# A change to a kernel

A Trainium2 kernel in raw Bass. Each change is traced through the code before it is run; then its result is given, and at the end why.

## The inputs

From the reference program:

~~~python
kernel_name = 'mk_adaln_attn_ffn_d1_seqx_r8_a2a8ef'
~~~

The reference program's inputs, by name, type and shape:

~~~text
x: float32 [64, 32, 512]
itok_B_0_15: int32 [64]
itok_B_2_6: int32 [64]
L0_cond_weights: float32 [16, 32, 32]
L0_attn_qkv_w: float32 [12288, 512]
L0_attn_out_w: float32 [512, 4096]
L0_attn_gate_w: float32 [4096, 512]
L0_attn_norm_w: float32 [4096]
L0_cond2_W_gate: float32 [1376, 512]
L0_cond2_W_up: float32 [1376, 512]
L0_cond2_W_down: float32 [512, 1376]
L0_cond2_A_gate: float32 [1, 16, 16, 512]
L0_cond2_B_gate: float32 [1, 16, 1376, 16]
L0_cond2_A_up: float32 [1, 16, 16, 512]
L0_cond2_B_up: float32 [1, 16, 1376, 16]
L0_cond2_A_down: float32 [1, 16, 16, 1376]
L0_cond2_B_down: float32 [1, 16, 512, 16]
L0_ffn_weight_real: float32 [512, 512]
L0_ffn_bias: float32 [512]
~~~

## The kernel

This version passes the check below. Parts that the changes do not touch are left out, as marked.

~~~python
from contextlib import ExitStack
import numpy as np
import concourse.bass as bass
from concourse import mybir
F32 = mybir.dt.float32
F32R = mybir.dt.float32r
I32 = mybir.dt.int32
U32 = mybir.dt.uint32
ALU = mybir.AluOpType
ACT = mybir.ActivationFunctionType
P = 128
BATCH, SEQ, HID = 64, 32, 512
TOK = BATCH * SEQ
KH = HID // P
NT = 512
NC = TOK // NT
TILES = TOK // P
TPC = NT // P
BPC = NT // SEQ
HEADS, D = 32, 128
CONDS, RANK = 16, 16
RK = CONDS * RANK // P
F = 1376
FC = -(-F // P)
EPS = 1e-5
HD = HEADS * D
UNITS = HEADS * NC
FUNITS = FC * NC
Q, K, G, O = range(4)
FOUT = KH + RK
GB = P // RANK
GT = GB * SEQ
NG = TOK // GT
GPC = NT // GT
LAST = UNITS - NC
FW_AT = [0, 512, 1024, 1536, 1792]
# ... lines 37 to 42 stand in the diff
        def sem(name):
            return ctx.enter_context(nc.semaphore(name))
        def sb(name, shape, dt=F32, scope=ctx):
            return scope.enter_context(nc.sbuf_tensor(name, shape, dt))
# ... lines 47 to 53 stand in the diff
        sq_acc = sb("sq_acc", [P, TOK])
        const = sb("const", [P, 4 + GB])
        cidx = sb("cidx", [P, TILES], I32)
        lidx = sb("lidx", [P, BATCH], I32)
        lidxf = sb("lidxf", [P, BATCH])
        lmask = sb("lmask", [P, RK, BATCH])
        ridx = sb("ridx", [P, NG], I32)
        fidx = sb("fidx", [P, 2, NG], U32)
        fstep = sb("fstep", [P, NG], U32)
        aidx = sb("aidx", [P, NG], U32)
        ones = sb("ones", [P, P])
        ident = sb("ident", [P, P])
        bias_sb = sb("bias_sb", [P, KH])
        alpha = sb("alpha", [P, KH])
        att = ExitStack()
        v_hi = sb("v_hi", [P, KH, 2 * D], F32R, att)
        v_lo = sb("v_lo", [P, KH, 2 * D], F32R, att)
        raw_v = sb("raw_v", [P, KH, 2 * D], F32, att)
        raw = sb("raw", [P, 4, HID], F32, att)
        w_hi, w_lo = [None, None], [None, None]
# ... lines 74 to 80 stand in the diff
        qt = sb("qt", [P, NT], F32, att)
        kt = sb("kt", [P, NT], F32, att)
# ... lines 83 to 95 stand in the diff
        agt = td[:, 1, :].rearrange("p (b n) -> p b n", b=2)
        bdw = sb("bdw", [P, RK, HID])
# ... lines 98 to 115 stand in the diff
        ld_w = [sem(f"ld_w{p}") for p in range(4)]
        ld_v = sem("ld_v")
        ld_m = [sem(f"ld_m{p}") for p in range(2)]
        idx_done, mixw_zero, mixw_done = sem("idx_done"), sem("mixw_zero"), sem("mixw_done")
        mix_done, mix_hi, mix_lo = sem("mix_done"), sem("mix_hi"), sem("mix_lo")
        acc_zero = sem("acc_zero")
# ... lines 122 to 124 left out
        q_sil, k_sil, v_sil, g_tanh, sq_done = sem("q_sil"), sem("k_sil"), sem("v_sil"), sem("g_tanh"), sem("sq_done")
        s_masked, t1_done, goh_done, go_done = sem("s_masked"), sem("t1_done"), sem("goh_done"), sem("go_done")
        sq_added, out_acc = sem("sq_added"), sem("out_acc")
        ld_xt = [sem(f"ld_xt{c}") for c in range(NC)]
        ld_ag = [sem(f"ld_ag{n}") for n in range(2)]
        lidxf_done, lmask_done, ridx_done = sem("lidxf_done"), sem("lmask_done"), sem("ridx_done")
        fidx_done, fidx_seen, at_done, at_copied = sem("fidx_done"), sem("fidx_seen"), sem("at_done"), sem("at_copied")
        ss_done, ms_done, rec_done, rstd_done = sem("ss_done"), sem("ms_done"), sem("rec_done"), sem("rstd_done")
        nrm_done, x1_done, x1_hi, x1_lo = sem("nrm_done"), sem("x1_done"), sem("x1_hi"), sem("x1_lo")
# ... lines 134 to 136 left out
        fh_done, fl_done = sem("fh_done"), sem("fl_done")
        fg_done, fu_done, fo_done = sem("fg_done"), sem("fu_done"), sem("fo_done")
        fg_sil, fact_done, fah_done, fal_done, f_acc = sem("fg_sil"), sem("fact_done"), sem("fah_done"), sem("fal_done"), sem("f_acc")
        ld_bd, ld_lt = sem("ld_bd"), sem("ld_lt")
        sgn_done, abs_done, asum_done, alpha_done = sem("sgn_done"), sem("abs_done"), sem("asum_done"), sem("alpha_done")
# ... lines 142 to 151 stand in the diff
            pe.matmul(dst, w_h, x_l, start=False, stop=False)
            return pe.matmul(dst, w_l, x_h, start=False, stop=last)
        block = ctx.enter_context(nc.Block())
        @block.sync
        def _(sp):
            sp.dma_start(cidx[:, :], cond_idx).then_inc(ld_small, 16)
            sp.dma_start(const[:, :], consts).then_inc(ld_small, 16)
            def load_x(c):
# ... lines 160 to 169 stand in the diff
            sp.dma_start(ridx[:, :], rank_idx).then_inc(ld_late, 16)
            sp.dma_start(bias_sb[:, :], bias).then_inc(ld_late, 16)
            sp.dma_start(ident[:, :], eye).then_inc(ld_late, 16)
            def load_head(n):
                for p in range(4):
                    sp.wait_ge(wl_done, 4 * n + p - 3)
# ... lines 176 to 178 left out
            with sp.Fori(1, HEADS // 2) as m:
                sp.wait_ge(vl_done, 2 * m)
                sp.dma_start(raw_v[:, :, :], v_w[bass.ds(m, 1)].rearrange("a p k n -> p (a k) n")
                             ).then_inc(ld_v, 16)
                load_head(2 * m)
# ... lines 184 to 190 stand in the diff
                             ).then_inc(ld_f[p], 16)
            sp.dma_start(bdw[:, :, :], bdown_w).then_inc(ld_bd, 16)
            sp.dma_start(lin_tt[:, :, :], lin_t).then_inc(ld_lt, 16)
            with sp.Fori(1, FC) as f:
                for p in range(4):
                    sp.wait_ge(fl_done, 4 * f + p - 3)
# ... lines 197 to 199 left out
            for n in range(NC * KH):
                c, o = n // KH, n % KH
                sp.wait_ge(res_done, n + 1)
                sp.dma_start(out[o, :, ck(c)], res[:, n % 4, :]).then_inc(stored[n % 4], 16)
            for r in range(4):
                sp.wait_ge(stored[r], 16 * NC * KH // 4)
        @block.gpsimd
# ... lines 207 to 213 stand in the diff
            pool.memset(sq_acc[:, :], 0.0).then_inc(acc_zero, 1)
            def load_misc(n, par):
                pool.dma_start(mb[:, par, :], misc[bass.ds(n, 1)].rearrange("a p n -> p (a n)")
                               ).then_inc(ld_m[par], 16)
# ... lines 218 to 224 stand in the diff
                    load_misc(2 * m + par, par)
            def gather_a(g):
                if g >= 2:
                    pool.wait_ge(at_done, g - 1)
                pool.indirect_dma_start(ag[:, g % 2, :], None, a_w,
                                        bass.IndirectOffsetOnAxis(ap=aidx[:, g:g + 1], axis=0)
                                        ).then_inc(ld_ag[g % 2], 16)
            def gather_fb(par):
                for g in range(NG):
                    pool.indirect_dma_start(fb[par][:, g, :], None, b_w,
                                            bass.IndirectOffsetOnAxis(ap=fidx[:, par, g:g + 1], axis=0)
                                            ).then_inc(ld_fb[par], 16)
            def split_x1(c):
                pool.wait_ge(x1_hi, c + 1)
                pool.tensor_tensor(hx_lo[:, :, ck(c)], acc[:, :, ck(c)], hx_hi[:, :, ck(c)].bitcast(F32),
                                   ALU.subtract).then_inc(x1_lo, 1)
            pool.wait_ge(ridx_done, 3)
            pool.wait_ge(out_acc, 4 * LAST)
            pool.memset(fstep[:, :], 2 * CONDS * RANK).then_inc(fidx_done, 1)
            gather_a(0)
# ... lines 245 to 262 stand in the diff
                                   ).then_inc(fidx_done, 1)
                pool.wait_ge(fidx_done, 2 * m + par)
                pool.sem_inc(fidx_seen, 1)
                gather_fb(par)
            pool.wait_ge(fidx_done, 1)
            with pool.Fori(1, FC // 2) as m:
                next_fb(m, 0)
                next_fb(m, 1)
# ... lines 271 to 287 stand in the diff
                               hx_hi[:, k, ck(c)], hx_lo[:, k, ck(c)], k == 0, k == KH - 1)
                mm.then_inc(done, 1)
            def project_v(c, half):
                for t in range(2 * half, 2 * half + 2):
                    at = col(c * TPC + t)
                    for k in range(KH):
                        mm = three(pe, bank_v[:, col(t % 2, 2 * D)], hx_hi[:, k, at], hx_lo[:, k, at],
                                   v_hi[:, k, :], v_lo[:, k, :], k == 0, k == KH - 1)
                mm.then_inc(v_done, 1)
            def attend(u, v, par, c):
# ... lines 298 to 301 left out
                for t in range(TPC):
                    mm = pe.matmul(bank_o[:, col(t)], vt[:, c * TPC + t, col(par)], sm[:, col(t)],
                                   start=True, stop=True)
                mm.then_inc(o_done, 1)
            def project_out(u, par, n):
                g = 4 * u + n
                if n == 0:
                    pe.wait_ge(go_done, u + 1)
                if not isinstance(g, int) or g > 1:
                    pe.wait_ge(out_acc, g - 1)
                three(pe, bank_out[n % 2][:, :], w_hi[par][:, O, col(n)], w_lo[par][:, O, col(n)],
                      go_hi[:, :], go_lo[:, :], True, True).then_inc(out_done, 1)
            def unit(i, j):
# ... lines 315 to 345 left out
                wait(pe, s_masked, u)
                for t in range(TPC):
                    mm = pe.matmul(bank_s[:, col(t)], kt[:, col(t)], qt[:, col(t)], start=True, stop=True)
                mm.then_inc(s_done, 1)
# ... lines 350 to 357 stand in the diff
                    unit(i, j)
            def sum_squares(c):
                pe.wait_ge(sq_added, LAST + c + 1)
                wait(pe, ms_done, c)
                pe.matmul(bank_v[:, :], ones[:, :], sq_acc[:, ck(c)], start=True, stop=True
                          ).then_inc(ss_done, 1)
            pe.wait_ge(ones_set, 1)
            for j in range(2, 8):
                unit(HEADS // 2 - 1, j)
# ... lines 367 to 375 stand in the diff
                for m in range(2):
                    for k in range(KH):
                        mm = pe.transpose(banks[m][:, col(k)], ag[:, g % 2, col(KH * m + k)], ident[:, :])
                mm.then_inc(at_done, 1)
# ... lines 380 to 388 stand in the diff
                pe.wait_ge(x1_done, g // GPC + 1)
                if g >= 2:
# ... lines 391 to 403 stand in the diff
                                   lt[:, part, col(GPC * c + g, GT)], start=False, stop=(g == GPC - 1))
                mm.then_inc(done, 1)
            def funit(i, j, front=True):
                u, c, par, f = 8 * i + j, j % 4, j // 4 % 2, 2 * i + j // 4
                bpar, bf = (j - 1) // 4 % 2, 2 * i + (j - 1) // 4
                def downs(ns):
                    for n in ns:
                        g = FOUT * (u - 1) + n
                        if n == 0:
                            pe.wait_ge(fal_done, u)
                            if (j - 1) % 4 == 0:
                                pe.wait_ge(fl_done, 4 * bf + 4)
# ... lines 416 to 425 stand in the diff
                    wait(pe, fg_sil, u)
                    up_or_gate(par, 0, c, bank_q, fg_done)
                if j > 0:
                    downs(range(3))
                if front:
                    if c == 0:
                        pe.wait_ge(fl_done, 4 * f + 2)
                    wait(pe, fact_done, u)
                    up_or_gate(par, 1, c, bank_k, fu_done)
# ... lines 435 to 458 stand in the diff
                    n = KH * c + o
                    if n >= 4:
                        pe.wait_ge(res_act, n - 3)
                    for k in range(KH):
                        pe.matmul(banks[4 + n % 4][:, :], sgn[:, k, col(o)], y_hi[:, c % 2, k, :],
                                  start=(k == 0), stop=False)
# ... lines 465 to 484 stand in the diff
            def head_hi(n, p, par):
                act.wait_ge(ld_w[p], 16 * n + 16)
                act.activation(w_hi[par][:, p, :], raw[:, p, :], ACT.Copy).then_inc(wh_done, 1)
            def v_hi_half(m, half):
                if half == 0:
# ... lines 490 to 504 stand in the diff
                               bank_v[:, :].rearrange("p (t n) -> p t n", t=2), ACT.Silu).then_inc(v_sil, 1)
            def square(u):
# ... lines 507 to 513 stand in the diff
                act.wait_ge(q_done, u + 1)
                act.activation(qt[:, :], bank_q[:, :], ACT.Silu).then_inc(q_sil, 1)
                if j > 0:
                    square(u - 1)
                if ahead:
# ... lines 519 to 524 stand in the diff
                act.activation(kt[:, :], bank_k[:, :], ACT.Silu).then_inc(k_sil, 1)
# ... lines 526 to 532 stand in the diff
                    unit(i, j)
            def root(c):
                act.wait_ge(rec_done, c + 1)
                act.activation(sq_acc[:, ck(c)], sq_acc[:, ck(c)], ACT.Sqrt).then_inc(rstd_done, 1)
            def x1_his(c):
                act.wait_ge(x1_done, c + 1)
                act.activation(hx_hi[:, :, ck(c)], acc[:, :, ck(c)], ACT.Copy).then_inc(x1_hi, 1)
            def copy_at(g):
                act.wait_ge(at_done, g + 1)
                if g >= 2:
                    act.wait_ge(rank_done, g - 1)
# ... lines 544 to 569 stand in the diff
                wait(act, fact_done, u)
                act.activation(sg, bank_q[:, :], ACT.Silu).then_inc(fg_sil, 1)
                if ahead:
                    ffn_hi(f + 1, c, 1 - par)
                act.wait_ge(fact_done, u + 1)
                act.activation(fa_hi[:, :], ft, ACT.Copy).then_inc(fah_done, 1)
            for p in range(4):
                ffn_hi(0, p, 0)
            funit(0, 0)
            funit(0, 1)
            with act.Fori(0, FC // 2 - 1) as i:
                for j in range(2, 10):
# ... lines 582 to 593 stand in the diff
                    act.wait_ge(y_done, n + 1)
                    if c >= 2 and o == 0:
                        act.wait_ge(lin_done, KH * (c - 1))
                    act.activation(y_hi[:, c % 2, o, :], acc[:, o, ck(c)], ACT.Copy).then_inc(yh_done, 1)
            y_his(0)
            for c in range(NC):
# ... lines 600 to 611 left out
        def _(dve):
# ... lines 613 to 615 left out
            dve.memset(mixw[:, :, :], 0.0).then_inc(mixw_zero, 1)
            def head_lo(n, p, par):
                dve.wait_ge(wh_done, 4 * n + p + 1)
                dve.tensor_tensor(w_lo[par][:, p, :], raw[:, p, :], w_hi[par][:, p, :].bitcast(F32),
                                  ALU.subtract).then_inc(wl_done, 1)
            def v_lo_half(m, half):
                dve.wait_ge(vh_done, 2 * m + half + 1)
# ... lines 623 to 657 stand in the diff
                                  bank_s[:, :].rearrange("p (t n) -> p t n", t=TPC),
                                  mb[:, par, 0:P].unsqueeze(1).to_broadcast([P, TPC, P]),
                                  ALU.mult).then_inc(s_masked, 1)
            def gate_o(u, par, c):
                dve.wait_ge(g_tanh, u + 1)
                dve.wait_ge(sq_done, u + 1)
                dve.scalar_tensor_tensor(out=t1[:, :], in0=tg[:, :], scalar=1.0, in1=bank_o[:, :],
                                         op0=ALU.add, op1=ALU.mult).then_inc(t1_done, 1)
# ... lines 666 to 669 left out
                dve.scalar_tensor_tensor(out=go_lo[:, :], in0=t1[:, :], scalar=mb[:, par, P:P + 1],
                                         in1=go_hi[:, :].bitcast(F32), op0=ALU.mult, op1=ALU.subtract
                                         ).then_inc(go_done, 1)
                dve.tensor_tensor(sq_acc[:, ck(c)], sq_acc[:, ck(c)], sq[:, :], ALU.add
                                  ).then_inc(sq_added, 1)
            def add_out(u, c, n):
# ... lines 676 to 686 stand in the diff
                        v_lo_half(m + 1, c)
                if j > 0:
                    add_out(u - 1, bc, 0)
                    add_out(u - 1, bc, 1)
                if c == 0:
                    dve.wait_ge(ld_m[par], 16 * (i + j // 8) + 16)
                mask_s(u, par)
# ... lines 694 to 702 stand in the diff
            def mean(c):
                at = sq_acc[:, ck(c)]
                dve.wait_ge(ss_done, c + 1)
                dve.tensor_scalar(at, bank_v[:, :], 4.0 / HD, EPS, ALU.mult, ALU.add).then_inc(ms_done, 1)
                dve.wait_ge(ms_done, c + 1)
                dve.reciprocal(at, at).then_inc(rec_done, 1)
            def norm(c):
                at = acc[:, :, ck(c)]
                dve.wait_ge(rstd_done, c + 1)
                dve.tensor_tensor(at, at, sq_acc[:, ck(c)].unsqueeze(1).to_broadcast([P, KH, NT]),
# ... lines 713 to 745 stand in the diff
                dve.wait_ge(fo_done, FOUT * u + n + 1)
                dst = acc[:, n, ck(c)] if n < KH else td[:, n - KH, ck(c)]
                dve.tensor_tensor(dst, dst, bank_f[(FOUT * j + n) % 4][:, :], ALU.add).then_inc(f_acc, 1)
            def funit(i, j, front=True, ahead=True):
                u, c, par, f = 8 * i + j, j % 4, j // 4 % 2, 2 * i + j // 4
                if j > 0:
                    for n in range(3):
                        add_down(u - 1, j - 1, n)
                if ahead:
                    ffn_lo(f + 1, c, 1 - par)
                if j > 0:
                    for n in range(3, FOUT):
                        add_down(u - 1, j - 1, n)
                if front:
                    dve.wait_ge(fu_done, u + 1)
                    dve.wait_ge(fg_sil, u + 1)
                    dve.tensor_tensor(ft, sg, bank_k[:, :], ALU.mult).then_inc(fact_done, 1)
                    dve.wait_ge(fah_done, u + 1)
                    dve.tensor_tensor(fa_lo[:, :], ft, fa_hi[:, :].bitcast(F32), ALU.subtract
                                      ).then_inc(fal_done, 1)
            for p in range(4):
                ffn_lo(0, p, 0)
            funit(0, 0)
            dve.wait_ge(facc_zero, 1 + NC)
            funit(0, 1)
# ... lines 771 to 801 stand in the diff
                for o in range(KH):
# ... lines 803 to 805 left out
                    dve.tensor_tensor(r, r, hx_hi[:, o, ck(c)].bitcast(F32), ALU.add).then_inc(res_a, 1)
                    dve.wait_ge(res_a, n + 1)
                    dve.tensor_tensor(r, r, hx_lo[:, o, ck(c)].bitcast(F32), ALU.add).then_inc(res_done, 1)
# ... lines 809 to 819 left out
def kernel(**inputs):
# ... lines 821 to 825 left out
    def chunked(w):
        return np.asarray(w).reshape(-1, KH, P).transpose(2, 1, 0)
# ... lines 828 to 835 left out
    norm = np.asarray(inputs["L0_attn_norm_w"]).reshape(HEADS, D, 1)
# ... lines 837 to 851 left out
    a_w = np.concatenate([np.asarray(inputs[n])[0].reshape(CONDS * RANK, HID)
                          for n in ("L0_cond2_A_gate", "L0_cond2_A_up")], 1)
    bdown = np.asarray(inputs["L0_cond2_B_down"])[0].transpose(0, 2, 1).reshape(RK, P, HID).transpose(1, 0, 2)
    lin = np.asarray(inputs["L0_ffn_weight_real"])
    rows = np.arange(P)
    consts = np.stack([rows % SEQ, rows // RANK, rows // RANK + P // RANK, rows % RANK]
# ... lines 858 to 864 stand in the diff
        consts=consts, eye=np.eye(P, dtype=np.float32),
        cond_w=np.asarray(inputs["L0_cond_weights"]).reshape(CONDS * SEQ, SEQ),
        head_w=head_w, v_w=v_w, misc=misc, a_w=a_w, ffn_w=ffn_w, b_w=b_w, bdown_w=bdown,
        lin_t=chunked(lin),
        bias=np.asarray(inputs["L0_ffn_bias"]).reshape(KH, P).T,
# ... lines 870 to 879 left out
~~~

## The check

Each version is built for the chip and then run in the instruction-level simulator with its race detector on. The run must end, and the outputs must be finite and agree with the reference within bounds. A version can fail by a data race, a semaphore race, a deadlock, NaN or inf, wrong values, a read of memory that it has not written, or a refusal by the build. The simulator fills memory that was never written with NaN and refuses most reads of bytes that still belong to an earlier tile.

## Change 1, to the kernel above

~~~diff
--- before.py
+++ after.py
@@ -37,6 +37,10 @@
 def wait(eng, sem, value):
     if not isinstance(value, int) or value > 0:
         eng.wait_ge(sem, value)
+def ck(c):
+    return slice(c * NT, (c + 1) * NT)
+def col(n, w=P):
+    return slice(n * w, (n + 1) * w)
 def build(nc, x_tok, x_t, cond_idx, lora_idx, rank_idx, consts, eye, cond_w, head_w, v_w, misc, a_w,
           ffn_w, b_w, bdown_w, lin_t, bias, out):
     with ExitStack() as ctx:
@@ -47,7 +51,9 @@
         banks = [ctx.enter_context(nc.psum_tensor(f"bank{n}", [P, NT], F32)) for n in range(8)]
         bank_q, bank_k, bank_g, bank_v, bank_s, bank_o, bank_x0, bank_x1 = banks
         bank_out = [bank_x0, bank_x1]
+        bank_rank = [bank_s, bank_g]
         bank_f = [bank_s, bank_o, bank_x0, bank_x1]
+        bank_bd = [bank_g, bank_v]
         acc = sb("acc", [P, KH, TOK])
         hx_hi = sb("hx_hi", [P, KH, TOK], F32R)
         hx_lo = sb("hx_lo", [P, KH, TOK], F32R)
@@ -74,7 +80,8 @@
         w_hi[0] = sb("w_hi0", [P, 4, HID], F32R, att)
         w_lo[0] = sb("w_lo0", [P, 4, HID], F32R, att)
         mixw = sb("mixw", [P, TILES, P], F32, att)
-        gath = sb("gath", [P, TILES, 2 * SEQ], F32, att)
+        gath = sb("gath", [P, TILES, SEQ], F32, att)
+        sm = sb("sm", [P, NT], F32, att)
         w_hi[1] = sb("w_hi1", [P, 4, HID], F32R, att)
         w_lo[1] = sb("w_lo1", [P, 4, HID], F32R, att)
         mb = sb("mb", [P, 2, P + 1], F32, att)
@@ -83,13 +90,13 @@
         vt = sb("vt", [P, TILES, 2 * D], F32, att)
         tg = sb("tg", [P, NT], F32, att)
         sq = sb("sq", [P, NT], F32, att)
-        sm = sb("sm", [P, NT], F32, att)
         t1 = sb("t1", [P, NT], F32, att)
         go_hi = sb("go_hi", [P, NT], F32R, att)
         go_lo = sb("go_lo", [P, NT], F32R, att)
         gidx = sb("gidx", [P, TILES], U32, att)
         att.close()
         lt = sb("lt", [P, 4, TOK])
+        x_c = [lt[:, c, :].rearrange("p (k n) -> p k n", k=KH) for c in range(NC)]
         fb = [lt[:, 2 + par, :].rearrange("p (g n) -> p g n", g=NG) for par in range(2)]
         td = sb("td", [P, RK, TOK])
         ag = td[:, 0, :].rearrange("p (b n) -> p b n", b=2)
@@ -98,18 +105,20 @@
         lin_tt = sb("lin_tt", [P, KH, HID])
         ffn = ExitStack()
         fraw = sb("fraw", [P, FW_AT[-1]], F32, ffn)
-        fw_hi = sb("fw_hi", [P, 2, FW_AT[-1]], F32R, ffn)
-        fw_lo = sb("fw_lo", [P, 2, FW_AT[-1]], F32R, ffn)
         fa_hi = sb("fa_hi", [P, NT], F32R, ffn)
         fa_lo = sb("fa_lo", [P, NT], F32R, ffn)
+        fw_hi, fw_lo = [], []
+        for par in range(2):
+            fw_hi.append(sb(f"fw_hi{par}", [P, FW_AT[-1]], F32R, ffn))
+            fw_lo.append(sb(f"fw_lo{par}", [P, FW_AT[-1]], F32R, ffn))
         sg = sq_acc[:, 0:NT]
         ft = sq_acc[:, NT:2 * NT]
         ffn.close()
-        sgn = sb("sgn", [P, KH, HID], F32R)
         y_hi = sb("y_hi", [P, 2, KH, NT], F32R)
         y_lo = sb("y_lo", [P, 2, KH, NT], F32R)
+        sgn = sb("sgn", [P, KH, HID], F32R)
         res = lt[:, 0, :].rearrange("p (r n) -> p r n", r=4)
-        absw = lt[:, 1, :].rearrange("p (k n) -> p k n", k=KH)
+        absw = [fraw[:, col(k, HID)] for k in range(KH - 1)] + [sq_acc[:, 2 * NT:2 * NT + HID]]
         ld_small, ones_set, ld_late = sem("ld_small"), sem("ones_set"), sem("ld_late")
         ld_gath = [sem(f"ld_gath{c}") for c in range(NC)]
         ld_x = [sem(f"ld_x{c}") for c in range(NC)]
@@ -142,10 +151,8 @@
         td_masked, bd_done, y_done, yh_done, yl_done = sem("td_masked"), sem("bd_done"), sem("y_done"), sem("yh_done"), sem("yl_done")
         lin_done, res_act, res_a, res_done = sem("lin_done"), sem("res_act"), sem("res_a"), sem("res_done")
         stored = [sem(f"stored{r}") for r in range(4)]
-        def ck(c):
-            return slice(c * NT, (c + 1) * NT)
-        def col(n, w=P):
-            return slice(n * w, (n + 1) * w)
+        def bank_mix(n):
+            return banks[n] if n < KH else [bank_o, bank_x0, bank_x1][(n - KH) % 3]
         x_tiles = acc[:, :, :].rearrange("p k (a n) -> p (k a) n", n=HID)
         def three(pe, dst, w_h, w_l, x_h, x_l, first, last):
             pe.matmul(dst, w_h, x_h, start=first, stop=False)
@@ -160,10 +167,10 @@
                 at = slice(c * TPC, (c + 1) * TPC)
                 sp.dma_start(x_tiles[:, at, :], x_tok[:, at, :]).then_inc(ld_x[c], 16)
             load_x(0)
-            load_x(1)
             sp.dma_start(raw_v[:, :, :], v_w[0]).then_inc(ld_v, 16)
             for p in range(4):
                 sp.dma_start(raw[:, p, :], head_w[0, p]).then_inc(ld_w[p], 16)
+            load_x(1)
             load_x(2)
             load_x(3)
             sp.dma_start(lidx[:, :], lora_idx).then_inc(ld_late, 16)
@@ -184,7 +191,7 @@
                 load_head(2 * m + 1)
             sp.wait_ge(out_acc, 4 * LAST)
             for c in range(NC):
-                sp.dma_start(lt[:, :, ck(c)], x_t[:, :, ck(c)]).then_inc(ld_xt[c], 16)
+                sp.dma_start(lt[:, c, :], x_t[:, c, :]).then_inc(ld_xt[c], 16)
             sp.wait_ge(out_acc, 4 * UNITS)
             for p in range(4):
                 sp.dma_start(fraw[:, FW_AT[p]:FW_AT[p + 1]], ffn_w[0, :, FW_AT[p]:FW_AT[p + 1]]
@@ -207,7 +214,7 @@
         def _(pool):
             pool.wait_ge(idx_done, 1)
             for t in range(TILES):
-                pool.indirect_dma_start(gath[:, t, 0:SEQ], None, cond_w,
+                pool.indirect_dma_start(gath[:, t, :], None, cond_w,
                                         bass.IndirectOffsetOnAxis(ap=gidx[:, t:t + 1], axis=0)
                                         ).then_inc(ld_gath[t // TPC], 16)
             pool.memset(ones[:, :], 1.0).then_inc(ones_set, 1)
@@ -218,7 +225,8 @@
             load_misc(0, 0)
             load_misc(1, 1)
             pool.wait_ge(mix_done, NC * KH)
-            pool.memset(acc[:, :, :], 0.0).then_inc(acc_zero, 1)
+            for c in range(NC):
+                pool.memset(acc[:, :, ck(c)], 0.0).then_inc(acc_zero, 1)
             with pool.Fori(1, HEADS // 2) as m:
                 for par in range(2):
                     pool.wait_ge(go_done, 8 * m - 4 + 4 * par)
@@ -245,18 +253,18 @@
             gather_a(1)
             for c in range(NC):
                 if c == NC - 1:
-                    pool.wait_ge(x1_done, NC)
+                    pool.wait_ge(x1_done, NC - 1)
                     gather_fb(0)
                 split_x1(c)
                 if c < NC - 1:
                     gather_a(2 * c + 2)
                     gather_a(2 * c + 3)
-            gather_fb(1)
             pool.wait_ge(x1_lo, NC)
             for c in range(NC):
                 pool.wait_ge(rank_done, GPC * (c + 1))
                 pool.memset(acc[:, :, ck(c)], 0.0).then_inc(facc_zero, 1)
             pool.memset(td[:, :, :], 0.0).then_inc(facc_zero, 1)
+            gather_fb(1)
             def next_fb(m, par):
                 pool.wait_ge(fu_done, 8 * m - 4 + 4 * par)
                 pool.tensor_tensor(fidx[:, par, :], fidx[:, par, :], fstep[:, :], ALU.add
@@ -271,17 +279,17 @@
             next_fb(FC // 2, 0)
         @block.tensor
         def _(pe):
-            for n in range(NC * KH):
-                c, k = n // KH, n % KH
-                if k == 0:
-                    pe.wait_ge(ld_x[c], 16)
-                    pe.wait_ge(mixw_done, 4 * (c + 1))
-                if n >= 8:
-                    pe.wait_ge(mix_lo, n - 7)
-                for t in range(TPC):
-                    mm = pe.matmul(banks[n % 8][:, col(t)], x_tiles[:, c * TPC + t, col(k)],
-                                   mixw[:, c * TPC + t, :], start=True, stop=True)
-                mm.then_inc(mix_done, 1)
+            def mix(c):
+                pe.wait_ge(ld_x[c], 16)
+                pe.wait_ge(mixw_done, 4 * (c + 1))
+                for k in range(KH):
+                    n = KH * c + k
+                    if n > KH + 2:
+                        pe.wait_ge(mix_lo, n - 2)
+                    for t in range(TPC):
+                        mm = pe.matmul(bank_mix(n)[:, col(t)], x_tiles[:, c * TPC + t, col(k)],
+                                       mixw[:, c * TPC + t, :], start=True, stop=True)
+                    mm.then_inc(mix_done, 1)
             def project(par, part, c, dst, done):
                 for k in range(KH):
                     mm = three(pe, dst[:, :], w_hi[par][:, part, col(k)], w_lo[par][:, part, col(k)],
@@ -350,8 +358,12 @@
                 if j > 0:
                     project_out(u - 1, bpar, 2)
                     project_out(u - 1, bpar, 3)
+            mix(0)
+            pe.wait_ge(mix_lo, KH)
+            unit(0, 0)
+            for c in range(1, NC):
+                mix(c)
             pe.wait_ge(mix_lo, NC * KH)
-            unit(0, 0)
             unit(0, 1)
             with pe.Fori(0, HEADS // 2 - 1) as i:
                 for j in range(2, 10):
@@ -367,9 +379,6 @@
                 if j >= 5:
                     sum_squares(j - 5)
             attend(UNITS - 1, 4 * (HEADS // 2), 1, NC - 1)
-            for n in range(4):
-                project_out(UNITS - 1, 1, n)
-            sum_squares(NC - 1)
             def transpose_a(g):
                 pe.wait_ge(ld_ag[g % 2], 16 * (g // 2) + 16)
                 wait(pe, at_copied, 2 * g)
@@ -380,9 +389,14 @@
             pe.wait_ge(q_sil, UNITS)
             pe.wait_ge(k_sil, UNITS)
             pe.wait_ge(ld_late, 64)
-            pe.wait_ge(go_done, UNITS)
             transpose_a(0)
+            pe.wait_ge(s_masked, UNITS)
+            pe.wait_ge(g_tanh, UNITS)
             for g in range(NG):
+                if g == 2:
+                    for n in range(4):
+                        project_out(UNITS - 1, 1, n)
+                    sum_squares(NC - 1)
                 if g + 1 < NG:
                     transpose_a(g + 1)
                 pe.wait_ge(at_copied, 2 * g + 2)
@@ -391,13 +405,13 @@
                     pe.wait_ge(rank_masked, g - 1)
                 for m in range(2):
                     for k in range(KH):
-                        mm = pe.matmul(banks[4 + g % 2][:, col(m, GT)], agt[:, g % 2, col(KH * m + k)],
+                        mm = pe.matmul(bank_rank[g % 2][:, col(m, GT)], agt[:, g % 2, col(KH * m + k)],
                                        acc[:, k, col(g, GT)], start=(k == 0), stop=(k == KH - 1))
                 mm.then_inc(rank_done, 1)
             def up_or_gate(par, part, c, dst, done):
                 for k in range(KH):
                     at = slice(FW_AT[part] + k * P, FW_AT[part] + (k + 1) * P)
-                    three(pe, dst[:, :], fw_hi[:, par, at], fw_lo[:, par, at],
+                    three(pe, dst[:, :], fw_hi[par][:, at], fw_lo[par][:, at],
                           hx_hi[:, k, ck(c)], hx_lo[:, k, ck(c)], k == 0, False)
                 for g in range(GPC):
                     mm = pe.matmul(dst[:, col(g, GT)], fb[par][:, GPC * c + g, col(part)],
@@ -416,10 +430,12 @@
                         if not isinstance(g, int) or g > 3:
                             pe.wait_ge(f_acc, g - 3)
                         at = slice(FW_AT[2] + n * P, FW_AT[2] + (n + 1) * P)
-                        three(pe, bank_f[(FOUT * (j - 1) + n) % 4][:, :], fw_hi[:, bpar, at],
-                              fw_lo[:, bpar, at], fa_hi[:, :], fa_lo[:, :], True, True
+                        three(pe, bank_f[(FOUT * (j - 1) + n) % 4][:, :], fw_hi[bpar][:, at],
+                              fw_lo[bpar][:, at], fa_hi[:, :], fa_lo[:, :], True, True
                               ).then_inc(fo_done, 1)
                 if front:
+                    if isinstance(i, int) and i == 0:
+                        pe.wait_ge(x1_lo, c + 1)
                     if c == 0:
                         pe.wait_ge(fl_done, 4 * f + 1)
                         pe.wait_ge(ld_fb[par], 16 * NG * (i + j // 8) + 16 * NG)
@@ -435,24 +451,37 @@
                 if j > 0:
                     downs(range(3, FOUT))
             pe.wait_ge(rank_masked, NG)
-            pe.wait_ge(x1_lo, NC)
             funit(0, 0)
             funit(0, 1)
+            pe.wait_ge(x1_lo, NC)
             with pe.Fori(0, FC // 2 - 1) as i:
                 for j in range(2, 10):
                     funit(i, j)
-            for j in range(2, 13):
-                funit(FC // 2 - 1, j, front=j < 12)
             def bdown(c):
                 pe.wait_ge(td_masked, c + 1)
                 for o in range(KH):
                     n = KH * c + o
-                    if n >= 4:
-                        pe.wait_ge(y_done, n - 3)
+                    if n >= 2:
+                        pe.wait_ge(y_done, n - 1)
                     for r in range(RK):
-                        mm = pe.matmul(banks[n % 4][:, :], bdw[:, r, col(o)], td[:, r, ck(c)],
+                        mm = pe.matmul(bank_bd[n % 2][:, :], bdw[:, r, col(o)], td[:, r, ck(c)],
                                        start=(r == 0), stop=(r == RK - 1))
                     mm.then_inc(bd_done, 1)
+            def sum_weights():
+                pe.wait_ge(abs_done, KH)
+                for o in range(KH):
+                    for k in range(KH):
+                        mm = pe.matmul(bank_bd[0][:, o:o + 1], absw[k][:, col(o)], ones[:, 0:1],
+                                       start=(k == 0), stop=(k == KH - 1))
+                mm.then_inc(asum_done, 1)
+            for j in range(2, 13):
+                funit(FC // 2 - 1, j, front=j < 12)
+                if j == 9:
+                    sum_weights()
+                    pe.wait_ge(alpha_done, 1)
+                    pe.wait_ge(ld_bd, 16)
+                if j >= 10:
+                    bdown(j - 10)
             def linear(c):
                 pe.wait_ge(yl_done, KH * (c + 1))
                 for o in range(KH):
@@ -465,20 +494,10 @@
                         mm = pe.matmul(banks[4 + n % 4][:, :], sgn[:, k, col(o)], y_lo[:, c % 2, k, :],
                                        start=False, stop=(k == KH - 1))
                     mm.then_inc(lin_done, 1)
+            bdown(NC - 1)
             pe.wait_ge(f_acc, FOUT * FUNITS)
-            pe.wait_ge(ld_bd, 16)
-            bdown(0)
-            pe.wait_ge(abs_done, KH)
-            for o in range(KH):
-                for k in range(KH):
-                    mm = pe.matmul(banks[4][:, o:o + 1], absw[:, k, col(o)], ones[:, 0:1],
-                                   start=(k == 0), stop=(k == KH - 1))
-            mm.then_inc(asum_done, 1)
-            pe.wait_ge(alpha_done, 1)
             pe.wait_ge(sgn_done, KH)
             for c in range(NC):
-                if c + 1 < NC:
-                    bdown(c + 1)
                 linear(c)
         @block.scalar
         def _(act):
@@ -490,15 +509,11 @@
                     act.wait_ge(ld_v, 16 * m + 16)
                 at = slice(2 * half, 2 * half + 2)
                 act.activation(v_hi[:, at, :], raw_v[:, at, :], ACT.Copy).then_inc(vh_done, 1)
-            for n in range(NC * KH):
-                c, k = n // KH, n % KH
-                if n == 8:
-                    v_hi_half(0, 0)
-                    v_hi_half(0, 1)
-                    for p in range(4):
-                        head_hi(0, p, 0)
-                act.wait_ge(mix_done, n + 1)
-                act.activation(hx_hi[:, k, ck(c)], banks[n % 8][:, :], ACT.Copy).then_inc(mix_hi, 1)
+            def mix_his(c):
+                for k in range(KH):
+                    act.wait_ge(mix_done, KH * c + k + 1)
+                    act.activation(hx_hi[:, k, ck(c)], bank_mix(KH * c + k)[:, :], ACT.Copy
+                                   ).then_inc(mix_hi, 1)
             def silu_v(u_v, c, half):
                 act.wait_ge(v_done, 2 * u_v + half + 1)
                 act.activation(vt[:, c * TPC + 2 * half:c * TPC + 2 * half + 2, :],
@@ -507,7 +522,7 @@
                 act.wait_ge(o_done, u + 1)
                 wait(act, sq_added, u)
                 act.activation(sq[:, :], bank_o[:, :], ACT.Square).then_inc(sq_done, 1)
-            def unit(i, j, ahead=True):
+            def unit(i, j, ahead=True, extra=None):
                 u, c, par, h, m = 8 * i + j, j % 4, j // 4 % 2, 2 * i + j // 4, i + j // 8
                 if par == 0:
                     silu_v(4 * m + c, c, 0)
@@ -519,6 +534,8 @@
                     head_hi(h + 1, c, 1 - par)
                     if par == 1 and c < 2:
                         v_hi_half(m + 1, c)
+                if extra:
+                    extra()
                 if par == 0:
                     silu_v(4 * m + c, c, 1)
                 act.wait_ge(k_done, u + 1)
@@ -526,7 +543,14 @@
                 act.wait_ge(g_done, u + 1)
                 wait(act, t1_done, u)
                 act.activation(tg[:, :], bank_g[:, :], ACT.Tanh, scale=0.5).then_inc(g_tanh, 1)
+            mix_his(0)
+            v_hi_half(0, 0)
+            v_hi_half(0, 1)
+            for p in range(4):
+                head_hi(0, p, 0)
             unit(0, 0)
+            for c in range(1, NC):
+                mix_his(c)
             unit(0, 1)
             with act.Fori(0, HEADS // 2 - 1) as i:
                 for j in range(2, 10):
@@ -544,26 +568,29 @@
                 for m in range(2):
                     act.activation(agt[:, g % 2, col(m, HID)], banks[m][:, :], ACT.Copy
                                    ).then_inc(at_copied, 1)
+            def between():
+                root(1)
+                x1_his(0)
             for j in range(2, 8):
-                unit(HEADS // 2 - 1, j, ahead=j < 4)
-                if j >= 6:
-                    root(j - 6)
+                unit(HEADS // 2 - 1, j, ahead=j < 4, extra={6: lambda: root(0), 7: between}.get(j))
             square(UNITS - 1)
-            x1_his(0)
-            root(2)
             copy_at(0)
             copy_at(1)
+            root(2)
             x1_his(1)
+            copy_at(2)
+            copy_at(3)
             root(3)
-            for c in range(1, NC):
-                copy_at(2 * c)
-                copy_at(2 * c + 1)
-                if c + 1 < NC:
-                    x1_his(c + 1)
+            x1_his(2)
+            copy_at(4)
+            copy_at(5)
+            x1_his(3)
+            copy_at(6)
+            copy_at(7)
             def ffn_hi(f, p, par):
                 act.wait_ge(ld_f[p], 16 * f + 16)
                 at = slice(FW_AT[p], FW_AT[p + 1])
-                act.activation(fw_hi[:, par, at], fraw[:, at], ACT.Copy).then_inc(fh_done, 1)
+                act.activation(fw_hi[par][:, at], fraw[:, at], ACT.Copy).then_inc(fh_done, 1)
             def funit(i, j, ahead=True):
                 u, c, par, f = 8 * i + j, j % 4, j // 4 % 2, 2 * i + j // 4
                 act.wait_ge(fg_done, u + 1)
@@ -582,12 +609,16 @@
                     funit(i, j)
             for j in range(2, 12):
                 funit(FC // 2 - 1, j, ahead=j < 8)
-            act.wait_ge(f_acc, FOUT * FUNITS)
-            act.wait_ge(ld_lt, 16)
-            for k in range(KH):
-                act.activation(absw[:, k, :], lin_tt[:, k, :], ACT.Abs).then_inc(abs_done, 1)
-            for k in range(KH):
-                act.activation(sgn[:, k, :], lin_tt[:, k, :], ACT.Sign).then_inc(sgn_done, 1)
+                if j == 8:
+                    act.wait_ge(fl_done, 4 * FC)
+                    act.wait_ge(ld_lt, 16)
+                    for k in range(KH):
+                        act.activation(absw[k], lin_tt[:, k, :], ACT.Abs).then_inc(abs_done, 1)
+                if j == 9:
+                    act.wait_ge(fo_done, FOUT * (FUNITS - NC))
+                    for k in range(KH):
+                        act.activation(sgn[:, k, :], lin_tt[:, k, :], ACT.Sign).then_inc(sgn_done, 1)
+            act.wait_ge(fo_done, FOUT * FUNITS)
             def y_his(c):
                 for o in range(KH):
                     n = KH * c + o
@@ -623,35 +654,26 @@
                 at = slice(2 * half, 2 * half + 2)
                 dve.tensor_tensor(v_lo[:, at, :], raw_v[:, at, :], v_hi[:, at, :].bitcast(F32),
                                   ALU.subtract).then_inc(vl_done, 1)
-            dve.wait_ge(mixw_zero, 1)
-            for c in range(NC):
+            def mixing_weights(c):
                 ts = slice(c * TPC, (c + 1) * TPC)
                 dve.wait_ge(ld_gath[c], 16 * TPC)
                 for b in range(4):
                     rows = slice(SEQ * b, SEQ * (b + 1))
-                    dve.tensor_copy(mixw[rows, ts, rows], gath[rows, ts, 0:SEQ]).then_inc(mixw_done, 1)
-            for n in range(NC * KH):
-                c, k = n // KH, n % KH
-                if n == 8:
-                    v_lo_half(0, 0)
-                    v_lo_half(0, 1)
-                    for p in range(4):
-                        head_lo(0, p, 0)
-                dve.wait_ge(mix_hi, n + 1)
-                dve.tensor_tensor(hx_lo[:, k, ck(c)], banks[n % 8][:, :], hx_hi[:, k, ck(c)].bitcast(F32),
-                                  ALU.subtract).then_inc(mix_lo, 1)
-            dve.wait_ge(ld_late, 64)
-            dve.tensor_scalar(aidx[:, :], ridx[:, :], float(RANK), const[:, 3:4], ALU.mult, ALU.add
-                              ).then_inc(ridx_done, 1)
-            dve.wait_ge(ridx_done, 1)
-            for par in range(2):
-                dve.tensor_scalar(fidx[:, par, :], aidx[:, :], float(par * CONDS * RANK), None, ALU.add
-                                  ).then_inc(ridx_done, 1)
-            dve.tensor_copy(lidxf[:, :], lidx[:, :]).then_inc(lidxf_done, 1)
-            dve.wait_ge(lidxf_done, 1)
-            for r in range(RK):
-                dve.tensor_scalar(lmask[:, r, :], lidxf[:, :], const[:, 1 + r:2 + r], 0.5,
-                                  ALU.is_equal, ALU.mult).then_inc(lmask_done, 1)
+                    dve.tensor_copy(mixw[rows, ts, rows], gath[rows, ts, :]).then_inc(mixw_done, 1)
+            def mix_los(c):
+                for k in range(KH):
+                    dve.wait_ge(mix_hi, KH * c + k + 1)
+                    dve.tensor_tensor(hx_lo[:, k, ck(c)], bank_mix(KH * c + k)[:, :],
+                                      hx_hi[:, k, ck(c)].bitcast(F32), ALU.subtract).then_inc(mix_lo, 1)
+            dve.wait_ge(mixw_zero, 1)
+            mixing_weights(0)
+            mix_los(0)
+            v_lo_half(0, 0)
+            v_lo_half(0, 1)
+            for p in range(4):
+                head_lo(0, p, 0)
+            for c in range(1, NC):
+                mixing_weights(c)
             def mask_s(u, par):
                 dve.wait_ge(s_done, u + 1)
                 dve.tensor_tensor(sm[:, :].rearrange("p (t n) -> p t n", t=TPC),
@@ -676,11 +698,13 @@
                 dve.wait_ge(out_done, 4 * u + n + 1)
                 dve.tensor_tensor(acc[:, n, ck(c)], acc[:, n, ck(c)], bank_out[n % 2][:, :], ALU.add
                                   ).then_inc(out_acc, 1)
-            def unit(i, j, ahead=True):
+            def unit(i, j, ahead=True, extra=None):
                 u, c, par, h, m = 8 * i + j, j % 4, j // 4 % 2, 2 * i + j // 4, i + j // 8
                 bc, bpar = (j - 1) % 4, (j - 1) // 4 % 2
                 if j > 0:
                     gate_o(u - 1, bpar, bc)
+                if extra:
+                    extra()
                 if ahead:
                     head_lo(h + 1, c, 1 - par)
                     if par == 1 and c < 2:
@@ -694,9 +718,24 @@
                 if j > 0:
                     add_out(u - 1, bc, 2)
                     add_out(u - 1, bc, 3)
+            unit(0, 0)
+            for c in range(1, NC):
+                mix_los(c)
             dve.wait_ge(acc_zero, 2)
-            unit(0, 0)
             unit(0, 1)
+            dve.wait_ge(acc_zero, 1 + NC)
+            dve.wait_ge(ld_late, 64)
+            dve.tensor_scalar(aidx[:, :], ridx[:, :], float(RANK), const[:, 3:4], ALU.mult, ALU.add
+                              ).then_inc(ridx_done, 1)
+            dve.wait_ge(ridx_done, 1)
+            for par in range(2):
+                dve.tensor_scalar(fidx[:, par, :], aidx[:, :], float(par * CONDS * RANK), None, ALU.add
+                                  ).then_inc(ridx_done, 1)
+            dve.tensor_copy(lidxf[:, :], lidx[:, :]).then_inc(lidxf_done, 1)
+            dve.wait_ge(lidxf_done, 1)
+            for r in range(RK):
+                dve.tensor_scalar(lmask[:, r, :], lidxf[:, :], const[:, 1 + r:2 + r], 0.5,
+                                  ALU.is_equal, ALU.mult).then_inc(lmask_done, 1)
             with dve.Fori(0, HEADS // 2 - 1) as i:
                 for j in range(2, 10):
                     unit(i, j)
@@ -713,33 +752,35 @@
                                   ALU.mult).then_inc(nrm_done, 1)
                 dve.wait_ge(nrm_done, c + 1)
                 dve.wait_ge(ld_xt[c], 16)
-                dve.tensor_tensor(at, at, lt[:, :, ck(c)], ALU.add).then_inc(x1_done, 1)
+                dve.tensor_tensor(at, at, x_c[c], ALU.add).then_inc(x1_done, 1)
             def mask_ranks(g):
                 dve.wait_ge(rank_done, g + 1)
                 dve.tensor_tensor(lt[:, 0:2, col(g, GT)].rearrange("p m (b s) -> p m b s", s=SEQ),
-                                  banks[4 + g % 2][:, :].rearrange("p (m b s) -> p m b s", m=2, s=SEQ),
+                                  bank_rank[g % 2][:, :].rearrange("p (m b s) -> p m b s", m=2, s=SEQ),
                                   const[:, 4:4 + GB].unsqueeze(1).unsqueeze(3).to_broadcast([P, 2, GB, SEQ]),
                                   ALU.mult).then_inc(rank_masked, 1)
             for j in range(2, 8):
-                unit(HEADS // 2 - 1, j, ahead=j < 4)
-                if j >= 5:
+                unit(HEADS // 2 - 1, j, ahead=j < 4,
+                     extra={6: lambda: norm(0), 7: lambda: norm(1)}.get(j))
+                if j in (5, 6):
                     mean(j - 5)
-                if j >= 7:
-                    norm(j - 7)
             gate_o(UNITS - 1, 1, NC - 1)
+            mask_ranks(0)
+            mask_ranks(1)
             for n in range(4):
                 add_out(UNITS - 1, NC - 1, n)
-            mean(NC - 1)
-            norm(1)
-            for c in range(NC):
-                mask_ranks(GPC * c)
-                mask_ranks(GPC * c + 1)
-                if c + 2 < NC:
-                    norm(c + 2)
+            mean(2)
+            norm(2)
+            mask_ranks(2)
+            mean(3)
+            mask_ranks(3)
+            norm(3)
+            for g in range(4, NG):
+                mask_ranks(g)
             def ffn_lo(f, p, par):
                 dve.wait_ge(fh_done, 4 * f + p + 1)
                 at = slice(FW_AT[p], FW_AT[p + 1])
-                dve.tensor_tensor(fw_lo[:, par, at], fraw[:, at], fw_hi[:, par, at].bitcast(F32),
+                dve.tensor_tensor(fw_lo[par][:, at], fraw[:, at], fw_hi[par][:, at].bitcast(F32),
                                   ALU.subtract).then_inc(fl_done, 1)
             def add_down(u, j, n):
                 c = j % 4
@@ -771,31 +812,39 @@
             with dve.Fori(0, FC // 2 - 1) as i:
                 for j in range(2, 10):
                     funit(i, j)
-            for j in range(2, 13):
-                funit(FC // 2 - 1, j, front=j < 12, ahead=j < 8)
             dve.wait_ge(lmask_done, RK)
-            for c in range(NC):
+            def mask_td(c):
+                dve.wait_ge(f_acc, FOUT * (FUNITS - NC + c + 1))
                 for r in range(RK):
                     at = td[:, r, ck(c)].rearrange("p (b s) -> p b s", s=SEQ)
                     half = lmask[:, r, c * BPC:(c + 1) * BPC].unsqueeze(2).to_broadcast([P, BPC, SEQ])
                     m = dve.tensor_tensor(at, at, half, ALU.mult)
                 m.then_inc(td_masked, 1)
-                if c == 0:
-                    dve.wait_ge(asum_done, 1)
-                    dve.tensor_scalar(alpha[:, :], banks[4][:, 0:KH], 1.0 / HID, None, ALU.mult
-                                      ).then_inc(alpha_done, 1)
-            def y_los(c):
+            def add_bdown(c):
                 for o in range(KH):
                     n = KH * c + o
                     dve.wait_ge(bd_done, n + 1)
-                    dve.tensor_tensor(acc[:, o, ck(c)], acc[:, o, ck(c)], banks[n % 4][:, :], ALU.add
+                    dve.tensor_tensor(acc[:, o, ck(c)], acc[:, o, ck(c)], bank_bd[n % 2][:, :], ALU.add
                                       ).then_inc(y_done, 1)
+            for j in range(2, 13):
+                funit(FC // 2 - 1, j, front=j < 12, ahead=j < 8)
+                if j == 9:
+                    dve.wait_ge(asum_done, 1)
+                    dve.tensor_scalar(alpha[:, :], bank_bd[0][:, 0:KH], 1.0 / HID, None, ALU.mult
+                                      ).then_inc(alpha_done, 1)
+                if j >= 9:
+                    mask_td(j - 9)
+                if j >= 11:
+                    add_bdown(j - 11)
+            def y_los(c):
                 for o in range(KH):
                     n = KH * c + o
                     dve.wait_ge(yh_done, n + 1)
                     dve.tensor_tensor(y_lo[:, c % 2, o, :], acc[:, o, ck(c)],
                                       y_hi[:, c % 2, o, :].bitcast(F32), ALU.subtract).then_inc(yl_done, 1)
             y_los(0)
+            add_bdown(2)
+            add_bdown(3)
             for c in range(NC):
                 if c + 1 < NC:
                     y_los(c + 1)
@@ -858,7 +907,7 @@
                       + [0.5 * (rows // RANK == j) for j in range(GB)], 1).astype(np.float32)
     arrays = dict(
         x_tok=x.reshape(TILES, P, HID).transpose(1, 0, 2),
-        x_t=chunked(x.reshape(TOK, HID)),
+        x_t=x.reshape(NC, NT, KH, P).transpose(3, 0, 2, 1).reshape(P, NC, KH * NT),
         cond_idx=np.repeat(cond.reshape(TILES, 4).T, SEQ, 0),
         lora_idx=np.repeat(lora.reshape(1, BATCH), P, 0),
         rank_idx=np.repeat(lora.reshape(NG, GB).T, RANK, 0),
~~~

### Trace

1. Hunks in order.
   - `ck`/`col` move to module level.
   - `bank_rank = [bank_s, bank_g]` and `bank_bd = [bank_g, bank_v]` are added.
   - `gath` is halved, and `sm` moves next to it.
   - `x_c` views of `lt` are added. `fw_hi`/`fw_lo` become per-parity tensors, `sgn` goes after `y_lo`, and `absw` lies over `fraw` and `sq_acc`.
   - `bank_mix` (banks 0-3, then bank_o, x0, x1) is added. The SP load order and the `lt`/`x_t` layout change.
   - Pool: per-chunk `acc_zero`, `gather_fb(0)` after `x1_done` 3, `gather_fb(1)` later.
   - PE: `mix(c)` around `unit(0, 0)`, the last `project_out` moved to g == 2, rank banks, per-chunk `x1_lo`, `sum_weights` and `bdown` inside the last FFN loop.
   - ACT: `mix_his`, roots and `x1_his` placed in units 6 and 7, abs and sign placed in the last FFN loop.
   - DVE: mixing reordered, index work after `unit(0, 1)`, norms inside units, `mask_td` and `add_bdown` inside the last loop.

2. Overlay, in KiB from the start of `att`: v_hi 0-4, v_lo 4-8, raw_v 8-12, raw 12-20, w_hi0 20-28, w_lo0 28-36, mixw 36-44, gath 44-46, sm 46-48, w_hi1 48-56, w_lo1 56-64. Afterwards lt is 0-32 and td 32-48, so slot 1 of `agt` (44-48) covers `sm`. Is `sm` still live when `copy_at(1)` writes there? ACT first runs `square(UNITS - 1)`, which waits `o_done` 128, the last `attend`, the final reader of `sm`. Closed.

3. Mix at the start. `mix(0)` fills banks 0-3, and `pe.wait_ge(mix_lo, KH)` precedes `unit(0, 0)`. For n = 4..6 the banks o, x0, x1 are fresh; n = 7 reuses bank_o and waits `mix_lo` 5, the subtraction of n = 4. ACT and DVE both run their `unit(0, 0)` before chunk 1, as PE does. `acc` is cleared after `mix_done` 16; DVE waits `acc_zero` 2 (sq_acc plus chunk 0) before adding into chunk 0, then 5. Consistent.

4. End of attention, u = 124..127. `sum_squares(0)` after PE unit 5 waits `sq_added` 125, from `gate_o(124)` in DVE unit 5. `mean(0)` follows that unit, `root(0)` is in ACT unit 6, and `norm(0)` in DVE unit 6. The chain for c = 1 sits one unit later and closes the same way. `norm(1)` waits `rstd_done` 2, whose `root(1)` follows `square(126)`; nothing there depends on `norm(1)`.

5. Rank loop. Banks s and g are guarded by `s_masked` 128 and `g_tanh` 128. At g = 2 PE issues `project_out(127, n)`; DVE reaches `add_out` after `mask_ranks(0)` and `mask_ranks(1)`, which need ranks 0 and 1, already issued. `sum_squares(3)` waits `ms_done` 3 from `mean(2)`, which follows the four add_outs. `transpose_a(3)` waits `at_copied` 6 from `copy_at(2)`, after `root(2)` and `x1_his(1)`, both satisfied. At g = 5 and 6, `x1_his(3)` needs `norm(3)`, which follows `mask_ranks(3)`, and rank 3 is done. No cycle.

6. Does `gather_fb(0)` overwrite `x_c[2]` too early? It waits `x1_done` 3, which `norm(2)` raises after its read. `gather_fb(1)` writes lt[:, 3] after `rank_done` 8, and rank 6 waited `x1_done` 4. `mask_ranks` writes over x_c[0] and x_c[1], read by the earlier `norm(0)` and `norm(1)`; it waits `rank_done`, and before rank 0 PE waited `x1_done` 1 and `s_masked` 128, from `mask_s(127)`, which follows `norm(1)` in DVE unit 7. The Pool's `wait_ge(x1_lo, NC)` precedes clearing `acc`. Closed.

7. FFN overlay: fraw 60-67, fa_hi 67-69, fa_lo 69-71, hi0 71-78, lo0 78-85, hi1 85-92, lo1 92-99. Later y_hi is 60-76, y_lo 76-92, sgn 92-100. `sgn` covers lo1, whose last reader is the down of unit 39. ACT waits `fo_done` 6·40 = 240 before the sign, which covers that. `absw` over fraw waits `fl_done` 44, after the final weight split. Its fourth piece is sq_acc 1024:1536, outside `sg` and `ft`. Closed.

8. Last FFN loop, i = 4, u = 32 + j. At j = 9 PE runs `sum_weights`, waiting `abs_done` 4; ACT produces that after its j = 8. It then waits `alpha_done`, which DVE raises after its j = 9 from `asum_done`. DVE's j = 9 needs only PE funits up to 9. No cycle here. DVE then runs `mask_td(0)`, waiting `f_acc` 6·41 = 246, reached by `add_down(40, ...)` inside its own j = 9. So `td_masked` reaches 1.

9. At j = 10 PE runs funit 10 (u = 42), whose `downs` serve unit 41, bringing `fo_done` to 6·42 = 252. Then `if j >= 10: bdown(j - 10)` runs `bdown(0)`: `td_masked` 1 is met; n = 0 writes bank_g, n = 1 writes bank_v. At n = 2, `if n >= 2: pe.wait_ge(y_done, n - 1)` asks for `y_done` 1. Who raises it, and when?

10. The increment printed is in `add_bdown`, first called by `if j >= 11: add_bdown(j - 11)`, after DVE's `funit(4, 11)`. That funit starts with `add_down(42, 10, 0)`, waiting `fo_done` ≥ FOUT·42 + 0 + 1 = 253. The 253rd `fo_done` comes from `downs` for unit 42, issued inside PE's funit j = 11, after `bdown(0)` in PE's program.

11. Could DVE pass by another route? After its j = 10 it runs `mask_td(1)` (needs `f_acc` 252, from add_down of unit 41, available), then enters funit 11 and stops at 253. `fu_done` 44 later in that funit also needs PE j = 11. PE stops at `y_done` 1 with two of four `bdown(0)` groups issued. The former code had four banks and waited only from n = 4, after the whole loop; now there are two banks with KH = 4 groups per chunk, so a whole `bdown` cannot be issued ahead of its reader.

12. Remaining places, briefly: `add_bdown(2)` and `add_bdown(3)` after `y_los(0)` lie beyond the stop. The `x_t` reshape to [P, NC, KH·NT] with k outer matches `x_c`'s `(k n)`.

13. Weighing: the forecast is a hang on every schedule. PE waits for `y_done` 1, held by DVE behind `fo_done` 253, held by PE behind the same wait. No race or earlier fault was found in the printed lines ahead of it.

Verdict before the run: it deadlocks (chance of passing: 3 in 100).

### Result

The version deadlocked.

~~~text
DeadlockException: Deadlock detected!
simulate(): machine quiescent with 46 timeline(s) still parked — deadlock:
  core 0 I-208: parked on SemWait { wait: SyncWait { sync_type: semaphore, id: 201, ant_name: Some("res_done"), wait_mode: sem_ge_imm, wait_value: Some(1), wait_reg: None }, receive_overhead_ns: 0 }
  core 0 I-3713: parked on SemWait { wait: SyncWait { sync_type: semaphore, id: 195, ant_name: Some("y_done"), wait_mode: sem_ge_imm, wait_value: Some(1), wait_reg: None }, receive_overhead_ns: 29 }
  core 0 I-4573: parked on SemWait { wait: SyncWait { sync_type: semaphore, id: 179, ant_name: Some("fg_done"), wait_mode: sem_ge_imm, wait_value: S
~~~

## Trying a fix

Steps 9 to 11 found this fault: the parked `y_done` with wait value 1 is PE's wait at n = 2 of `bdown(0)`, while `add_bdown(0)` comes only after DVE's `funit` 11. A repair must place each `add_bdown` before DVE's next `funit`.

~~~diff
--- before.py
+++ after.py
@@ -835,6 +835,6 @@
                 if j >= 9:
                     mask_td(j - 9)
-                if j >= 11:
-                    add_bdown(j - 11)
+                if j >= 10:
+                    add_bdown(j - 10)
             def y_los(c):
                 for o in range(KH):
@@ -844,5 +844,4 @@
                                       y_hi[:, c % 2, o, :].bitcast(F32), ALU.subtract).then_inc(yl_done, 1)
             y_los(0)
-            add_bdown(2)
             add_bdown(3)
             for c in range(NC):
~~~

At j = 10, 11 and 12 DVE masks chunk j - 9, then drains `bdown(j - 10)`, so `td_masked` and `y_done` stay ahead of PE. `add_bdown(3)` alone remains after `y_los(0)`, which needs only `y_done` 4 and `fo_done` 264. Each chunk is added once and the total stays 16. Banks g and v are free of FFN work. The remaining risk is a fault in the tail that the hang hid. Chance of passing: 88 in 100.

The patched version passed the check.

The pass confirms that the cycle is gone and that no second fault lay behind it. The patch cures the fault; it was not run on a chip. It moves the drains of chunks 0 and 1 ahead of DVE's `funit` 11 and 12, which breaks the cycle, and the drain of chunk 2 ahead of `y_los(0)`, which the cure does not need. "A repair must place each `add_bdown`" there is too strict: issuing `bdown` later on PE would also do. The two hunks were not tested singly.

## Why change 1 failed

The rule comes from the code. `bank_bd = [bank_g, bank_v]` has two banks, and a chunk of `bdown` has KH = 4 groups, so its third group needs the first one drained, and the drain has to be reachable without any later PE work. Before the change the four banks held one whole chunk, and `bdown` ran after the FFN loop, where DVE had no more `fo_done` to wait for.

A chip would hang too (not run): the Trainium skill's page "Debugging Trainium Hangs" lists unsatisfiable semaphore waits as a cause.

The trace in hindsight. Steps 9 to 11 decided it, and their counts hold.

Step 5 ties g = 5 as well as g = 6 to `x1_his(3)` ("At g = 5 and 6, `x1_his(3)` needs `norm(3)`"); this is false for g = 5 only. At g = 5 PE needs `at_copied` 12, from `copy_at(5)`, which precedes `x1_his(3)`, and `x1_done` 3. At g = 6 PE asks for `x1_done` 4, and `transpose_a(7)` asks for `at_copied` 14, from `copy_at(6)` behind `x1_his(3)`. The conclusion of no cycle there stands.

Step 3's fresh banks rest partly on left-out lines of PE's unit. The patched version settles in the simulator the start, rank and overlay doubts of steps 2 to 7.

To carry over. When a producer issues more groups than it has banks, check that the drains it waits for come, in the consumer engine's program, before any wait on work that the producer issues after those groups.
